# A change to a kernel

A Trainium2 kernel in Tile for eight cores. Each change is traced through the code before it is run; then its result is given, and at the end why.

## The inputs

From the reference program:

~~~python
kernel_name = 'mk_xattn_ffn_d1_seqx_r4_db638b'
~~~

The reference program's inputs, by name, type and shape, before any split over the cores:

~~~text
x: bfloat16 [16, 256, 256]
ctx_1024: bfloat16 [16, 256, 256]
L0_xattn_igate_kernel: bfloat16 [768, 8]
L0_xattn_igate_bias: bfloat16 [8]
L0_xattn_fgate_kernel: bfloat16 [768, 8]
L0_xattn_fgate_bias: bfloat16 [8]
L0_xattn_outnorm_weight: bfloat16 [8, 32]
L0_ffn_w12: bfloat16 [8, 1024, 256]
L0_ffn_w3: bfloat16 [8, 256, 512]
L0_ffn_gate_w: bfloat16 [8, 256]
~~~

## The kernel

This version passes the check below. Parts that the changes do not touch are left out, as marked.

~~~python
import math
from contextlib import ExitStack
import concourse.bass as bass
import concourse.tile as tile
from concourse import mybir
from concourse.libnrt import PhysicalAddress, get_dma_mask_from_physical, logical_to_physical_core_id
BF = mybir.dt.bfloat16
F32 = mybir.dt.float32
U32 = mybir.dt.uint32
I32 = mybir.dt.int32
ALU = mybir.AluOpType
ACT = mybir.ActivationFunctionType
AX = mybir.AxisListType
ENG = mybir.EngineType
GROUPS = [list(range(8))]
MESH = ("core_a", "core_b", "hbm")
C = 64
# ... lines 18 to 24 left out
def kernel(tc, ins, outs):
    nc = tc.nc
    V, S, G, T = nc.vector, nc.scalar, nc.gpsimd, nc.tensor
# ... lines 28 to 31 left out
    with (
        tc.sbuf_pool(name="const", bufs=1) as cp,
        tc.sbuf_pool(name="work", bufs=2) as wp,
        tc.psum_pool(name="psA", bufs=2) as psA,
        tc.psum_pool(name="psB", bufs=2) as psB,
        tc.psum_pool(name="psH", bufs=1) as psH,
        tc.psum_pool(name="psM", bufs=1) as psM,
        ExitStack() as stack,
    ):
        x_sb = cp.tile([128, 4, 256], BF, name="x_sb")
        c_sb = cp.tile([128, 4, 256], BF, name="c_sb")
        wraw = cp.tile([128, 2, 6, 8], BF, name="wraw")
        w12_sb = cp.tile([128, 8, 256], BF, name="w12_sb")
        w3_sb = cp.tile([128, 2, 512], BF, name="w3_sb")
        braw = cp.tile([48, 1], BF, name="braw")
        ow_sb = cp.tile([128, 256], BF, name="ow_sb")
        gw_sb = cp.tile([8, 256], BF, name="gw_sb")
        nc.sync.dma_start(out=x_sb[:], in_=x[:, :, :].rearrange("b (s p) d -> p (b s) d", p=128))
        nc.scalar.dma_start(out=c_sb[:], in_=ctx[:, :, :].rearrange("b (s p) d -> p (b s) d", p=128))
        nc.sync.dma_start(out=wraw[:, 0], in_=ins[pre + "fgate_kernel"][:, :].rearrange("(k p) n -> p k n", p=128))
        nc.sync.dma_start(out=wraw[:, 1], in_=ins[pre + "igate_kernel"][:, :].rearrange("(k p) n -> p k n", p=128))
        G.memset(braw[:], 0.0)
        for b in range(2):
            for r0, nm in ((0, "fgate_bias"), (32, "igate_bias")):
                nc.scalar.dma_start(
                    out=braw[r0 + 8 * b : r0 + 8 * b + 8, 0:1], in_=ins[pre + nm][:].rearrange("(n o) -> n o", o=1)
                )
        nc.sync.dma_start(out=w12_sb[:], in_=ins["L0_ffn_w12"][0, :, :].rearrange("(j p) d -> p j d", p=128))
        nc.sync.dma_start(out=w3_sb[:], in_=ins["L0_ffn_w3"][0, :, :].rearrange("(j p) d -> p j d", p=128))
        nc.sync.dma_start(out=gw_sb[:], in_=ins["L0_ffn_gate_w"][:, :])
        nc.sync.dma_start(
            out=ow_sb[:], in_=ins[pre + "outnorm_weight"][:, :].rearrange("h d -> (h d)").partition_broadcast(128)
        )
        S.preload_act_table_set("natural_log_exp_and_others")
        dif = cp.tile([128, 128], F32, name="dif")
        iotaC = cp.tile([128, C], BF, name="iotaC")
        iota8 = cp.tile([128, 2, 8], F32, name="iota8")
        d16 = cp.tile([128, 16], F32, name="d16")
        ident = cp.tile([128, 128], BF, name="ident")
        identf = cp.tile([128, 128], F32, name="identf")
        neg = cp.tile([128, 4, 128], BF, name="neg")
        tri = cp.tile([128, 128], BF, name="tri")
        cen = cp.tile([128, 128], BF, name="cen")
        sel16 = cp.tile([48, 16], F32, name="sel16")
        sel = cp.tile([48, 16, 128], BF, name="sel")
        m2 = cp.tile([48, 256], BF, name="m2")
        wz = cp.tile([128, 2, 6, 48], BF, name="wz")
        bias = cp.tile([48, 1], F32, name="bias")
        v1 = cp.tile([128, 4, 8, 33], BF, name="v1")
        cTm = [cp.tile([128, 4, 2, 256], BF, name=f"cTm{b}") for b in range(2)]
        sb_ = [cp.tile([128, 2, 4, 33], BF, name=f"sb{b}") for b in range(2)]
        G.iota(dif[:], [[1, 128]], base=0, channel_multiplier=-1, allow_small_or_imprecise_dtypes=True)
        G.iota(d16[:], [[1, 16]], base=0, channel_multiplier=-1, allow_small_or_imprecise_dtypes=True)
        G.memset(wz[:], 0.0)
        G.memset(cen[:], 0.0)
        for k in range(4):
            G.memset(cen[32 * k : 32 * k + 32, 32 * k : 32 * k + 32], -1.0 / 32.0)
        G.memset(v1[:, :, :, 32:33], 1.0)
        for b in range(2):
            for g in range(2):
                c0 = 32 * g + 8 * b
                G.tensor_copy(wz[:, b, :, c0 : c0 + 8], wraw[:, g])
        G.memset(m2[:], 0.0)
        st6 = cp.tile([128, 4, 6], F32, name="st6")
        mv = cp.tile([128, 4, 2], F32, name="mv")
        lnv = cp.tile([128, 4], F32, name="lnv")
        rs = cp.tile([128, 4], F32, name="rs")
        q_sb = cp.tile([128, 4, 256], BF, name="q_sb")
        cT = [cp.tile([128, 2, 256], BF, name=f"cT{b}") for b in range(2)]
        qT = [cp.tile([128, 2, 256], BF, name=f"qT{b}") for b in range(2)]
        wT = [cp.tile([128, 1024], BF, name=f"wT{k}") for k in range(3)]
        wall = [cp.tile([128, 8, 1024], BF, name=f"wall{k}") for k in range(3)]
        af = cp.tile([16, 256], F32, name="af")
        mf = cp.tile([16, 256], F32, name="mf")
        ef = cp.tile([16, 256], F32, name="ef")
        lf = cp.tile([16, 256], F32, name="lf")
        cs = cp.tile([16, 256], F32, name="cs")
        av = cp.tile([16, 256], F32, name="av")
        mm = cp.tile([16, 256], F32, name="mm")
        rr = cp.tile([16, 4, 128], F32, name="rr")
        aT = cp.tile([128, 2, 16], F32, name="aT")
        wf = cp.tile([128, 4, 16], F32, name="wf")
        def transp(ps, src, b):
            for dt in range(2):
                for st in range(2):
                    T.transpose(ps[:, dt, 128 * st : 128 * st + 128], src[:, 2 * b + st, 128 * dt : 128 * dt + 128], ident[:])
# ... lines 118 to 124 stand in the diff
            for i in range(4):
                V.bn_stats(st6[:, i], x_sb[:, i])
            for i in range(4):
                V.bn_aggr(mv[:, i], st6[:, i])
            S.activation(lnv[:], mv[:, :, 1], ACT.Ln, bias=1e-5)
            S.activation(rs[:], lnv[:], ACT.Exp, scale=-0.5)
            V.tensor_scalar(identf[:], dif[:], 0.0, None, ALU.is_equal)
            V.tensor_scalar(sel16[:], d16[0:48], 0.0, None, ALU.is_equal)
            V.scalar_tensor_tensor(sel16[:], d16[0:48], -32.0, sel16[:], ALU.is_equal, ALU.add)
            pc = [psA.tile([128, 2, 256], BF, name="pm") for _ in range(2)]
            for b in range(2):
                transp(pc[b], c_sb, b)
            for b in range(2):
                S.copy(cT[b][:], pc[b][:])
            for i in range(4):
                V.tensor_scalar(q_sb[:, i], x_sb[:, i], mv[:, i, 0:1], rs[:, i : i + 1], ALU.subtract, ALU.mult)
            gp = psM.tile([48, 256], F32, name="yp")
            n = 0
            for b in range(2):
# ... lines 144 to 154 stand in the diff
            pq_ = [psB.tile([128, 2, 256], BF, name="pq") for _ in range(2)]
            for b in range(2):
                transp(pq_[b], q_sb, b)
            V.tensor_scalar(sel[:], sel16[:].unsqueeze(2).to_broadcast([48, 16, 128]), -1.0, None, ALU.mult)
            S.copy(qT[0][:], pq_[0][:])
            V.tensor_copy(qT[1][:], pq_[1][:])
            pw = psM.tile([128, 1024], BF, name="rt")
            for j in range(8):
                T.transpose(pw[:, 128 * j : 128 * j + 128], w12_sb[:, j, 0:128], ident[:])
            for b in range(2):
                for k in range(2):
                    T.matmul(gp[:], wz[:, b, k], qT[b][:, k], start=False, stop=(n == 11))
                    n += 1
            V.tensor_copy(bias[:], braw[:])
            V.tensor_copy(wT[0][:], pw[:])
            S.activation(af[:], gp[0:16], ACT.Abs, bias=bias[0:16])
            V.tensor_scalar(mf[:], gp[0:16], bias[0:16], 0.0, ALU.add, ALU.min)
            S.activation(ef[:], af[:], ACT.Exp, scale=-1.0)
            S.activation(lf[:], ef[:], ACT.Ln, bias=1.0)
            pw1 = psM.tile([128, 1024], BF, name="rt")
            for j in range(8):
                T.transpose(pw1[:, 128 * j : 128 * j + 128], w12_sb[:, j, 128:256], ident[:])
            V.tensor_copy(wT[1][:], pw1[:])
            V.tensor_tensor_scan(cs[:], mf[:], lf[:], 0.0, ALU.add, ALU.subtract)
# ... lines 179 to 185 stand in the diff
                    T.transpose(pw2[:, 256 * ht + 128 * j : 256 * ht + 128 * j + 128], w3_sb[:, j, 128 * ht : 128 * ht + 128], ident[:])
            S.copy(wT[2][:], pw2[:])
            V.tensor_copy(m2[0:16], mm[:])
            V.tensor_tensor(m2[32:48], mm[:], m2[0:16], ALU.subtract)
            M0 = mm[:, 127:128]
            V.tensor_scalar(rr[:, 0], av[:, 0:128], M0, HL, ALU.subtract, ALU.subtract)
            V.tensor_scalar(rr[:, 1], mm[:, 128:256], -1.0, M0, ALU.mult, ALU.add)
            V.scalar_tensor_tensor(rr[:, 2:4].rearrange("p a c -> p (a c)"), mm[:], -1.0, cs[:], ALU.mult, ALU.subtract)
            tps = psM.tile([128, 6, 16], F32, name="yp")
            for st in range(2):
                T.transpose(tps[:, st], av[:, 128 * st : 128 * st + 128], identf[0:16, 0:16])
            for st in range(4):
                T.transpose(tps[:, 2 + st], rr[:, st], identf[0:16, 0:16])
            V.tensor_scalar(aT[:], tps[:, 0:2], -HL, None, ALU.add)
            S.activation(wf[:], tps[:, 2:6], ACT.Exp)
            V.tensor_scalar(wf[:, 2:4], wf[:, 2:4], 4e12, None, ALU.min)
        for k in range(4):
            G.tensor_scalar(neg[:, k], dif[:], 0.0, -1e30, ALU.is_lt, ALU.mult)
        masked_keys(0)
        G.memset(cTm[1][:], 0.0)
        o_sb = [cp.tile([128, 2, 256], BF, name=f"o_sb{b}") for b in range(2)]
        oall = [cp.tile([128, 8, 512], BF, name=f"oall{b}") for b in range(2)]
        cc = stack.enter_context(
            tc.collective(replica_groups=GROUPS, shared_outs=[w[:] for w in wall] + [o[:] for o in oall], sems=5)
        )
        for k in range(3):
            inc = cc.remote_dma_broadcast_einops(wall[k][:], wT[k][:], remote_sem=cc.sems[k], repeat="R p f -> S p R f")
            cc.wait_inc(cc.sems[k], inc, acquire=[wall[k][:]])
        masked_keys(1)
        for b in range(2):
            G.memset(sb_[b][:], 0.0)
        G.tensor_scalar(tri[:], dif[:], 0.0, None, ALU.is_gt)
        G.iota(iotaC[:], [[1, C]], base=-256, channel_multiplier=0, allow_small_or_imprecise_dtypes=True)
        G.iota(iota8[:, 0], [[1, 8]], base=0, channel_multiplier=0, allow_small_or_imprecise_dtypes=True)
        G.iota(
            iota8[:, 1].rearrange("p (a j) -> p a j", j=2), [[2, 4], [-1, 2]], base=1, channel_multiplier=0,
            allow_small_or_imprecise_dtypes=True,
        )
        x1 = cp.tile([128, 4, 256], F32, name="x1")
        xln = cp.tile([128, 4, 256], BF, name="xln")
        gwT = cp.tile([128, 2, 8], F32, name="gwT")
        Gb = [cp.tile([128, 2, 8, C], BF, name=f"Gb{b}") for b in range(2)]
        Gw = [cp.tile([128, 2, 8, C], BF, name=f"Gw{b}") for b in range(2)]
        GT = [cp.tile([128, 2, 4, 128], BF, name=f"GT{b}") for b in range(2)]
        def rsqrt_dve(name, v, shape):
            y = wp.tile(shape, F32, name=name + "y")
            t = wp.tile(shape, F32, name=name + "t")
            yi = y[:].bitcast(I32)
            V.tensor_scalar(yi, v[:].bitcast(I32), 1, None, ALU.logical_shift_right)
            V.tensor_scalar(yi, yi, -1.0, float(0x5F3759DF), ALU.mult, ALU.add)
            for _ in range(3):
                V.tensor_tensor(t[:], y[:], y[:], ALU.mult)
# ... lines 238 to 460 stand in the diff
            for arm in tc.SwitchCoreId([ENG.Pool], n=256):
                rank = arm.logical % 8
                first = arm.logical - rank
                dst = phys(first, arm)
                pa = PhysicalAddress.from_phys(dst)
                cc.remote_dma(
                    oall[b][:, rank], o_sb[b][:].rearrange("p i d -> p (i d)"),
                    remote_sem=cc.sems[3 + b], pid=pa.pnc, routing_id=pa.rid,
                    dma_engine_mask=get_dma_mask_from_physical(arm.pa.phys, dst),
                )
                if rank == 0:
                    inc = sum(bin(get_dma_mask_from_physical(phys(first + r, arm), dst)).count("1") for r in range(8))
                    cc.wait_inc(cc.sems[3 + b], inc, acquire=[oall[b][:]])
            ov = out[:, :, :].rearrange("(r b) (s p) d -> p r b s d", b=2, p=128)
# ... lines 475 to 487 stand in the diff
~~~

## The check

Each version is built for the chip and then run in the instruction-level simulator with its race detector on. The run must end, and the outputs must be finite and agree with the reference within bounds. A version can fail by a data race, a semaphore race, a deadlock, NaN or inf, wrong values, a read of memory that it has not written, or a refusal by the build. The simulator fills memory that was never written with NaN and refuses most reads of bytes that still belong to an earlier tile. Tile gives a tile its slot at its first write; tiles of one tag take their slots in the order in which the code first writes them, while other ready work may be reordered; a deadlock over slots is found when the kernel is built.

## Change 1, to the kernel above

~~~diff
--- before.py
+++ after.py
@@ -118,7 +118,8 @@
         def masked_keys(b):
             for k in range(4):
                 G.tensor_copy(cTm[b][32 * k : 32 * k + 32, k], cT[b][32 * k : 32 * k + 32])
-        with tc.manual_schedule(engines={ENG.DVE, ENG.PE, ENG.Activation}):
+        stack.enter_context(tc.manual_schedule(engines={ENG.DVE, ENG.PE, ENG.Activation}))
+        if True:
             V.tensor_scalar(ident[:], dif[:], 0.0, None, ALU.is_equal)
             V.memset(cTm[0][:], 0.0)
             V.tensor_tensor(cen[:], cen[:], ident[:], ALU.add)
@@ -144,11 +145,11 @@
                 for k in range(2, 6):
                     T.matmul(gp[:], wz[:, b, k], cT[b][:, k % 2], start=(n == 0), stop=False)
                     n += 1
-            vp = psH.tile([128, 4, 256], F32, name="H")
+            vp = [psH.tile([128, 2, 256], F32, name=f"H{k}") for k in range(2)]
             for i in range(4):
                 for dt in range(2):
                     T.matmul(
-                        vp[:, i, 128 * dt : 128 * dt + 128],
+                        vp[i // 2][:, i % 2, 128 * dt : 128 * dt + 128],
                         cT[i // 2][:, dt, 128 * (i % 2) : 128 * (i % 2) + 128],
                         cen[:], start=True, stop=True,
                     )
@@ -179,7 +180,7 @@
             V.scalar_tensor_tensor(av[:], gp[32:48], bias[32:48], cs[:], ALU.add, ALU.subtract)
             V.tensor_tensor_scan(mm[:], av[:], av[:], -3.0e38, ALU.max, ALU.max)
             for j in range(2):
-                S.copy(v1[:, 2 * j : 2 * j + 2, :, 0:32], vp[:, 2 * j : 2 * j + 2].rearrange("p i (h d) -> p i h d", h=8))
+                S.copy(v1[:, 2 * j : 2 * j + 2, :, 0:32], vp[j][:].rearrange("p i (h d) -> p i h d", h=8))
             pw2 = psM.tile([128, 1024], BF, name="rt")
             for ht in range(4):
                 for j in range(2):
@@ -238,223 +239,233 @@
                 V.scalar_tensor_tensor(t[:], t[:], -0.5, v[:], ALU.mult, ALU.mult)
                 V.scalar_tensor_tensor(y[:], t[:], 1.5, y[:], ALU.add, ALU.mult)
             return y
-        def state(b):
-            v1s = wp.tile([128, 8, 33], BF, name="v1s")
-            V.tensor_tensor(v1s[:], v1[:, 2 * b], wf[:, 0, 8 * b : 8 * b + 8].unsqueeze(2).to_broadcast([128, 8, 33]), ALU.mult)
-            sp = psM.tile([128, 2, 4, 33], F32, name="yp")
-            for dt in range(2):
-                T.matmul(sp[:, dt], c_sb[:, 2 * b, 128 * dt : 128 * dt + 128], v1s[:, 4 * dt : 4 * dt + 4], start=True, stop=True)
-            for k in range(4):
-                r = slice(32 * k, 32 * k + 32)
-                if k % 2:
-                    S.copy(sb_[b][r, :, k], sp[r, :, k])
-                else:
-                    V.tensor_copy(sb_[b][r, :, k], sp[r, :, k])
-            hp = psM.tile([128, 8, 33], F32, name="yp")
-            for dt in range(2):
-                T.matmul(hp[:, 4 * dt : 4 * dt + 4], qT[b][:, dt, 128:256], sb_[b][:, dt], start=True, stop=True)
-            hs = wp.tile([128, 8, 33], BF, name="hs")
-            V.tensor_tensor(hs[:], hp[:], wf[:, 1, 8 * b : 8 * b + 8].unsqueeze(2).to_broadcast([128, 8, 33]), ALU.mult)
-            return hs
-        def attention(b):
-            H = psH.tile([128, 2, 8, 64], F32, name="H")
-            hs = None
-            for p in range(4):
-                pm = psA.tile([128, 2, 256], F32, name="pm")
-                pq = psB.tile([128, 2, 256], F32, name="pq")
-                D = wp.tile([128, 2, 256], BF, name="D")
-                Cm = wp.tile([128, 2, 256], BF, name="Cm")
-                for j in range(2):
-                    T.matmul(pm[:, j], sel[:, 8 * b + 2 * p + j], m2[:], start=(j == 0), stop=False, skip_group_check=True)
-                T.matmul(pm[:].rearrange("p j c -> p (j c)"), ident[:], neg[:], start=False, stop=True, skip_group_check=True)
-                for j in range(2):
-                    h = 2 * p + j
-                    for t in range(2):
-                        sl = slice(128 * t, 128 * t + 128)
-                        T.matmul(pq[:, j, sl], cTm[b][:, h % 4, h // 4, sl], qT[b][:, h // 4, sl], start=True, stop=True)
-                for t in range(2):
-                    for j in range(2):
-                        bh = 8 * b + 2 * p + j
-                        sl = slice(128 * t, 128 * t + 128)
-                        S.activation(D[:, j, sl], pm[:, j, sl], ACT.Exp, bias=aT[:, t, bh : bh + 1])
+        class Batch:
+            def __init__(self, b):
+                self.b = b
+                self.Cm, self.H = {}, {}
+            def A(self, g):
+                b, t, k = self.b, g // 2, g % 2
+                sl = slice(128 * t, 128 * t + 128)
+                pm = psA.tile([128, 4, 128], F32, name="pm")
+                pq = psB.tile([128, 4, 128], F32, name="pq")
+                D = wp.tile([128, 4, 128], BF, name="D")
+                Cm = self.Cm[g] = wp.tile([128, 4, 128], BF, name="Cm")
+                for j in range(4):
+                    T.matmul(pm[:, j], sel[:, 8 * b + 4 * k + j], m2[:, sl], start=(j == 0), stop=False, skip_group_check=True)
+                T.matmul(pm[:], ident[:], neg[:], start=False, stop=True, skip_group_check=True)
+                for j in range(4):
+                    T.matmul(pq[:, j], cTm[b][:, j, k, sl], qT[b][:, k, sl], start=True, stop=True)
+                for j in range(4):
+                    bh = 8 * b + 4 * k + j
+                    S.activation(D[:, j], pm[:, j], ACT.Exp, bias=aT[:, t, bh : bh + 1])
                 V.tensor_tensor(Cm[:], D[:], pq[:], ALU.mult)
-                for t in range(2):
-                    for j in range(2):
-                        h = 2 * p + j
-                        T.matmul(
-                            H[:, t, h, 0:33], Cm[:, j, 128 * t : 128 * t + 128], v1[:, 2 * b + t, h],
-                            start=(h == 0), stop=(t == 0), skip_group_check=True,
-                        )
-                if p == 0:
-                    hs = state(b)
-            T.matmul(H[:, 1, :, 0:33], ident[:], hs[:], start=False, stop=True, skip_group_check=True)
-            n = wp.tile([128, 2, 8], F32, name="n")
-            ssq = wp.tile([128, 2, 8], F32, name="ssq")
-            hw = wp.tile([128, 2, 8, 32], F32, name="hw")
-            sq = wp.tile([128, 2, 8, 32], F32, name="sq")
-            S.activation(sq[:], H[:, :, :, 0:32], ACT.Square)
-            V.scalar_tensor_tensor(n[:], H[:, :, :, 32], -1.0, wf[:, 2:4, 8 * b : 8 * b + 8], ALU.mult, ALU.max)
-            V.tensor_tensor(n[:], n[:], H[:, :, :, 32], ALU.max)
-            V.tensor_scalar(n[:], n[:], 1e-6, 1e-3, ALU.add, ALU.mult)
-            V.tensor_tensor(n[:], n[:], n[:], ALU.mult)
-            V.tensor_reduce(ssq[:], sq[:], AX.X, ALU.add)
-            vr = wp.tile([128, 2, 8], F32, name="vr")
-            V.scalar_tensor_tensor(vr[:], ssq[:], 1.0 / 32.0, n[:], ALU.mult, ALU.add)
-            V.tensor_tensor(
-                hw[:], H[:, :, :, 0:32],
-                ow_sb[:].rearrange("p (h d) -> p h d", h=8).unsqueeze(1).to_broadcast([128, 2, 8, 32]), ALU.mult,
-            )
-            lv = wp.tile([128, 2, 8], F32, name="lv")
-            rh = wp.tile([128, 2, 8], F32, name="rh")
-            S.activation(lv[:], vr[:], ACT.Ln)
-            S.activation(rh[:], lv[:], ACT.Exp, scale=-0.5)
-            t_ = wp.tile([128, 2, 256], F32, name="t")
-            for st in range(2):
-                i = 2 * b + st
+            def PV(self, g):
+                b, t, k = self.b, g // 2, g % 2
+                if k == 0:
+                    self.H[t] = psH.tile([128, 8, 64], F32, name=f"H{t}")
+                H = self.H[t]
+                for j in range(4):
+                    h = 4 * k + j
+                    T.matmul(H[:, h, 0:33], self.Cm[g][:, j], v1[:, 2 * b + t, h], start=(h == 0), stop=(t == 0), skip_group_check=True)
+            def st1(self):
+                b = self.b
+                self.v1s = wp.tile([128, 8, 33], BF, name="v1s")
                 V.tensor_tensor(
-                    t_[:, st].rearrange("p (h d) -> p h d", h=8), hw[:, st],
-                    rh[:, st].unsqueeze(2).to_broadcast([128, 8, 32]), ALU.mult,
+                    self.v1s[:], v1[:, 2 * b], wf[:, 0, 8 * b : 8 * b + 8].unsqueeze(2).to_broadcast([128, 8, 33]), ALU.mult
                 )
-                V.tensor_tensor(x1[:, i], t_[:, st], x_sb[:, i], ALU.add)
-        def router_weights():
-            gsum = cp.tile([8, 1], F32, name="gsum")
-            V.tensor_reduce(gsum[:], gw_sb[:], AX.X, ALU.add)
-            gwc = cp.tile([8, 256], F32, name="gwc")
-            V.scalar_tensor_tensor(gwc[:], gsum[:].to_broadcast([8, 256]), -1.0 / 256.0, gw_sb[:], ALU.mult, ALU.add)
-            gps2 = psM.tile([128, 2, 8], F32, name="rt")
-            for dt in range(2):
-                T.transpose(gps2[:, dt], gwc[:, 128 * dt : 128 * dt + 128], identf[0:8, 0:8])
-            V.tensor_copy(gwT[:], gps2[:])
-        def router(b):
-            xb = x1[:, 2 * b : 2 * b + 2]
-            xps = psM.tile([128, 2, 2, 128], F32, name="rt")
-            for st in range(2):
+            def st2(self):
+                b = self.b
+                sp = psM.tile([128, 2, 4, 33], F32, name="yp")
                 for dt in range(2):
-                    T.transpose(xps[:, st, dt], xb[:, st, 128 * dt : 128 * dt + 128], identf[:])
-            xT = wp.tile([128, 2, 2, 128], F32, name="xT")
-            S.copy(xT[:], xps[:])
-            sps = psM.tile([128, 2, 8], F32, name="rt")
-            for st in range(2):
+                    T.matmul(
+                        sp[:, dt], c_sb[:, 2 * b, 128 * dt : 128 * dt + 128], self.v1s[:, 4 * dt : 4 * dt + 4], start=True, stop=True
+                    )
+                for k in range(4):
+                    r = slice(32 * k, 32 * k + 32)
+                    if k % 2:
+                        S.copy(sb_[b][r, :, k], sp[r, :, k])
+                    else:
+                        V.tensor_copy(sb_[b][r, :, k], sp[r, :, k])
+            def st3(self):
+                b = self.b
+                hp = psM.tile([128, 8, 33], F32, name="yp")
                 for dt in range(2):
-                    T.matmul(sps[:, st], xT[:, st, dt], gwT[:, dt], start=(dt == 0), stop=(dt == 1))
-            s6 = wp.tile([128, 2, 6], F32, name="s6")
-            mv2 = wp.tile([128, 2, 2], F32, name="mv2")
-            for st in range(2):
-                V.bn_stats(s6[:, st], xb[:, st])
-            for st in range(2):
-                V.bn_aggr(mv2[:, st], s6[:, st])
-            if b == 0:
-                lv2 = wp.tile([128, 2], F32, name="lv2")
-                S.activation(lv2[:], mv2[:, :, 1], ACT.Ln, bias=1e-5)
-                rs2 = wp.tile([128, 2], F32, name="rs2")
-                S.activation(rs2[:], lv2[:], ACT.Exp, scale=-0.5)
-            else:
-                ve = wp.tile([128, 2], F32, name="ve")
-                V.tensor_scalar(ve[:], mv2[:, :, 1], 1e-5, None, ALU.add)
-                rs2 = rsqrt_dve("rs2", ve, [128, 2])
-            for st in range(2):
-                V.tensor_scalar(xln[:, 2 * b + st], xb[:, st], mv2[:, st, 0:1], rs2[:, st : st + 1], ALU.subtract, ALU.mult)
-            mx = wp.tile([128, 2, 8], F32, name="mx")
-            ix = wp.tile([128, 2, 8], U32, name="ix")
-            sc = wp.tile([128, 2, 8], F32, name="sc")
-            V.tensor_copy(sc[:], sps[:])
-            for st in range(2):
-                V.max(mx[:, st], sc[:, st])
-            for st in range(2):
-                V.max_index(ix[:, st], mx[:, st], sc[:, st])
-            ixf = wp.tile([128, 2, 2], F32, name="ixf")
-            V.tensor_copy(ixf[:], ix[:, :, 0:2])
-            mk = wp.tile([128, 2, 2, 8], F32, name="mk")
-            V.tensor_tensor(
-                mk[:],
-                iota8[:].unsqueeze(2).to_broadcast([128, 2, 2, 8]),
-                ixf[:].unsqueeze(3).to_broadcast([128, 2, 2, 8]),
-                ALU.is_equal,
-            )
-            msk = wp.tile([128, 2, 8], BF, name="msk")
-            V.tensor_tensor(msk[:], mk[:, :, 0], mk[:, :, 1], ALU.add)
-            pps = psM.tile([128, 2, 8], F32, name="rt")
-            T.matmul(pps[:], tri[:], msk[:], start=True, stop=True)
-            dd = wp.tile([128, 2], F32, name="dd")
-            V.tensor_tensor(dd[:], mx[:, :, 1], mx[:, :, 0], ALU.subtract)
-            V.tensor_tensor(dd[:], dd[:], rs2[:], ALU.mult)
-            pp = wp.tile([128, 2, 2], F32, name="pp")
-            if b == 0:
-                ee = wp.tile([128, 2], F32, name="ee")
-                S.activation(ee[:], dd[:], ACT.Exp)
-                dn = wp.tile([128, 2], F32, name="dn")
-                V.tensor_scalar(dn[:], ee[:], 1.0, None, ALU.add)
-            else:
-                th = wp.tile([128, 2], F32, name="th")
-                S.activation(th[:], dd[:], ACT.Tanh, scale=0.5)
-            posm = wp.tile([128, 2, 8], F32, name="posm")
-            V.scalar_tensor_tensor(posm[:], msk[:], -256.0, pps[:], ALU.mult, ALU.add)
-            for st in range(2):
+                    T.matmul(hp[:, 4 * dt : 4 * dt + 4], qT[b][:, dt, 128:256], sb_[b][:, dt], start=True, stop=True)
+                self.hs = wp.tile([128, 8, 33], BF, name="hs")
                 V.tensor_tensor(
-                    Gb[b][:, st],
-                    iotaC[:].unsqueeze(1).to_broadcast([128, 8, C]),
-                    posm[:, st].unsqueeze(2).to_broadcast([128, 8, C]),
+                    self.hs[:], hp[:], wf[:, 1, 8 * b : 8 * b + 8].unsqueeze(2).to_broadcast([128, 8, 33]), ALU.mult
+                )
+            def st4(self):
+                T.matmul(self.H[1][:, :, 0:33], ident[:], self.hs[:], start=False, stop=True, skip_group_check=True)
+            def T1(self, t):
+                b, H = self.b, self.H[t]
+                n = wp.tile([128, 8], F32, name="n")
+                ssq = wp.tile([128, 8], F32, name="ssq")
+                sq = wp.tile([128, 8, 32], F32, name="sq")
+                self.hw = wp.tile([128, 8, 32], F32, name="hw")
+                self.vr = wp.tile([128, 8], F32, name="vr")
+                S.activation(sq[:], H[:, :, 0:32], ACT.Square)
+                V.scalar_tensor_tensor(n[:], H[:, :, 32], -1.0, wf[:, 2 + t, 8 * b : 8 * b + 8], ALU.mult, ALU.max)
+                V.tensor_tensor(n[:], n[:], H[:, :, 32], ALU.max)
+                V.tensor_scalar(n[:], n[:], 1e-6, 1e-3, ALU.add, ALU.mult)
+                V.tensor_tensor(n[:], n[:], n[:], ALU.mult)
+                V.tensor_reduce(ssq[:], sq[:], AX.X, ALU.add)
+                V.scalar_tensor_tensor(self.vr[:], ssq[:], 1.0 / 32.0, n[:], ALU.mult, ALU.add)
+                V.tensor_tensor(self.hw[:], H[:, :, 0:32], ow_sb[:].rearrange("p (h d) -> p h d", h=8), ALU.mult)
+            def T2(self, t):
+                i = 2 * self.b + t
+                lv = wp.tile([128, 8], F32, name="lv")
+                rh = wp.tile([128, 8], F32, name="rh")
+                t_ = wp.tile([128, 256], F32, name="t")
+                S.activation(lv[:], self.vr[:], ACT.Ln)
+                S.activation(rh[:], lv[:], ACT.Exp, scale=-0.5)
+                V.tensor_tensor(
+                    t_[:].rearrange("p (h d) -> p h d", h=8), self.hw[:], rh[:].unsqueeze(2).to_broadcast([128, 8, 32]), ALU.mult
+                )
+                V.tensor_tensor(x1[:, i], t_[:], x_sb[:, i], ALU.add)
+            def R1(self, t):
+                b, i = self.b, 2 * self.b + t
+                if t == 0:
+                    self.rt = psM.tile([128, 2, 256], F32, name="rt")
+                    self.s6 = wp.tile([128, 2, 6], F32, name="s6")
+                    self.mv2 = wp.tile([128, 2, 2], F32, name="mv2")
+                    self.mx = wp.tile([128, 2, 8], F32, name="mx")
+                    self.ix = wp.tile([128, 2, 8], U32, name="ix")
+                    self.xT = wp.tile([128, 2, 2, 128], F32, name="xT")
+                for dt in range(2):
+                    T.transpose(self.rt[:, t, 128 * dt : 128 * dt + 128], x1[:, i, 128 * dt : 128 * dt + 128], identf[:])
+                S.copy(self.xT[:, t].rearrange("p a c -> p (a c)"), self.rt[:, t])
+                V.bn_stats(self.s6[:, t], x1[:, i])
+                V.bn_aggr(self.mv2[:, t], self.s6[:, t])
+            def R2(self, t):
+                sps = self.rt[:, t, 0:8]
+                for dt in range(2):
+                    T.matmul(sps, self.xT[:, t, dt], gwT[:, dt], start=(dt == 0), stop=(dt == 1))
+                V.max(self.mx[:, t], sps)
+                V.max_index(self.ix[:, t], self.mx[:, t], sps)
+            def R3(self):
+                b = self.b
+                self.mk = wp.tile([128, 2, 2, 8], F32, name="mk")
+                V.tensor_tensor(
+                    self.mk[:],
+                    iota8[:].unsqueeze(2).to_broadcast([128, 2, 2, 8]),
+                    self.ix[:, :, 0:2].unsqueeze(3).to_broadcast([128, 2, 2, 8]),
                     ALU.is_equal,
                 )
-            if b == 0:
-                V.reciprocal(pp[:, :, 0], dn[:])
-                V.tensor_tensor(pp[:, :, 1], ee[:], pp[:, :, 0], ALU.mult)
-            else:
-                V.tensor_scalar(pp[:, :, 0], th[:], -0.5, 0.5, ALU.mult, ALU.add)
-                V.tensor_scalar(pp[:, :, 1], th[:], 0.5, 0.5, ALU.mult, ALU.add)
-            tk = wp.tile([128, 2, 2, 8], F32, name="tk")
-            V.tensor_tensor(tk[:], mk[:], pp[:].unsqueeze(3).to_broadcast([128, 2, 2, 8]), ALU.mult)
-            tw = wp.tile([128, 2, 8], BF, name="tw")
-            V.tensor_tensor(tw[:], tk[:, :, 0], tk[:, :, 1], ALU.add)
-            for st in range(2):
-                G.tensor_tensor(Gw[b][:, st], Gb[b][:, st], tw[:, st].unsqueeze(2).to_broadcast([128, 8, C]), ALU.mult)
-            gtp = psM.tile([128, 2, 4, 128], BF, name="rt")
-            for st in range(2):
-                for p in range(4):
-                    T.transpose(gtp[:, st, p], Gw[b][:, st, 2 * p : 2 * p + 2].rearrange("p e c -> p (e c)"), ident[:])
-            V.tensor_copy(GT[b][:], gtp[:])
-        def experts(b):
-            xg = wp.tile([128, 2, 4, 4, C], BF, name="xg")
-            for st in range(2):
-                for dt in range(2):
-                    ps = (psA if dt == 0 else psB).tile([128, 4, 2, C], F32, name="pm" if dt == 0 else "pq")
-                    T.matmul(ps[:], xln[:, 2 * b + st, 128 * dt : 128 * dt + 128], Gb[b][:, st], start=True, stop=True)
-                    if st == 0:
-                        S.copy(xg[:, dt, :, 0:4:3], ps[:])
-                    else:
-                        V.tensor_copy(xg[:, dt, :, 2], ps[:, :, 0])
-                        V.tensor_copy(xg[:, dt, :, 1], ps[:, :, 1])
-            acc = accs[:, b]
-            for p in range(4):
-                yp = psM.tile([128, 2, 256], F32, name="yp")
-                for j in range(2):
-                    e = 2 * p + j
-                    h1 = psA.tile([128, 4, 2 * C], F32, name="pm")
-                    h2 = psB.tile([128, 4, 2 * C], F32, name="pq")
-                    for half, hp in ((0, h1), (1, h2)):
-                        for ht in range(4):
-                            for dt in range(2):
-                                c0 = 512 * half + 128 * ht
-                                T.matmul(
-                                    hp[:, ht], wall[dt][:, e, c0 : c0 + 128],
-                                    xg[:, dt, p, 2 * j : 2 * j + 2].rearrange("p a c -> p (a c)"),
-                                    start=(dt == 0), stop=(dt == 1),
-                                )
-                    sl = wp.tile([128, 4, 2 * C], BF, name="sl")
-                    S.activation(sl[:], h1[:], ACT.Silu)
-                    hid = wp.tile([128, 4, 2 * C], BF, name="hid")
-                    V.tensor_tensor(hid[:], sl[:], h2[:], ALU.mult)
+                msk = self.msk = wp.tile([128, 2, 8], BF, name="msk")
+                V.tensor_tensor(msk[:], self.mk[:, :, 0], self.mk[:, :, 1], ALU.add)
+                self.pps = self.rt[:, 0, 16:32].rearrange("p (a e) -> p a e", a=2)
+                T.matmul(self.pps, tri[:], msk[:], start=True, stop=True)
+            def R4(self):
+                b, mv2 = self.b, self.mv2
+                rs2 = wp.tile([128, 2], F32, name="rs2")
+                if b == 0:
+                    lv2 = wp.tile([128, 2], F32, name="lv2")
+                    S.activation(lv2[:], mv2[:, :, 1], ACT.Ln, bias=1e-5)
+                    S.activation(rs2[:], lv2[:], ACT.Exp, scale=-0.5)
+                else:
+                    ve = wp.tile([128, 2], F32, name="ve")
+                    V.tensor_scalar(ve[:], mv2[:, :, 1], 1e-5, None, ALU.add)
+                    rs2 = rsqrt_dve("rs2", ve, [128, 2])
+                self.rs2 = rs2
+                for t in range(2):
+                    G.tensor_scalar(
+                        xln[:, 2 * b + t], x1[:, 2 * b + t], mv2[:, t, 0:1], rs2[:, t : t + 1], ALU.subtract, ALU.mult
+                    )
+            def R5(self):
+                b = self.b
+                posm = wp.tile([128, 2, 8], F32, name="posm")
+                V.scalar_tensor_tensor(posm[:], self.msk[:], -256.0, self.pps, ALU.mult, ALU.add)
+                for t in range(2):
+                    V.tensor_tensor(
+                        Gb[b][:, t],
+                        iotaC[:].unsqueeze(1).to_broadcast([128, 8, C]),
+                        posm[:, t].unsqueeze(2).to_broadcast([128, 8, C]),
+                        ALU.is_equal,
+                    )
+            def R6(self):
+                b, mx, mk = self.b, self.mx, self.mk
+                dd = wp.tile([128, 2], F32, name="dd")
+                V.tensor_tensor(dd[:], mx[:, :, 1], mx[:, :, 0], ALU.subtract)
+                V.tensor_tensor(dd[:], dd[:], self.rs2[:], ALU.mult)
+                pp = wp.tile([128, 2, 2], F32, name="pp")
+                if b == 0:
+                    ee = wp.tile([128, 2], F32, name="ee")
+                    S.activation(ee[:], dd[:], ACT.Exp)
+                    dn = wp.tile([128, 2], F32, name="dn")
+                    V.tensor_scalar(dn[:], ee[:], 1.0, None, ALU.add)
+                    V.reciprocal(pp[:, :, 0], dn[:])
+                    V.tensor_tensor(pp[:, :, 1], ee[:], pp[:, :, 0], ALU.mult)
+                else:
+                    th = wp.tile([128, 2], F32, name="th")
+                    S.activation(th[:], dd[:], ACT.Tanh, scale=0.5)
+                    V.tensor_scalar(pp[:, :, 0], th[:], -0.5, 0.5, ALU.mult, ALU.add)
+                    V.tensor_scalar(pp[:, :, 1], th[:], 0.5, 0.5, ALU.mult, ALU.add)
+                tk = wp.tile([128, 2, 2, 8], F32, name="tk")
+                V.tensor_tensor(tk[:], mk[:], pp[:].unsqueeze(3).to_broadcast([128, 2, 2, 8]), ALU.mult)
+                tw = wp.tile([128, 2, 8], BF, name="tw")
+                V.tensor_tensor(tw[:], tk[:, :, 0], tk[:, :, 1], ALU.add)
+                for t in range(2):
+                    G.tensor_tensor(Gw[b][:, t], Gb[b][:, t], tw[:, t].unsqueeze(2).to_broadcast([128, 8, C]), ALU.mult)
+            def R7(self):
+                b = self.b
+                gtp = psM.tile([128, 2, 4, 128], BF, name="rt")
+                for t in range(2):
+                    for p in range(4):
+                        T.transpose(gtp[:, t, p], Gw[b][:, t, 2 * p : 2 * p + 2].rearrange("p e c -> p (e c)"), ident[:])
+                S.copy(GT[b][:], gtp[:])
+            def gather(self):
+                b = self.b
+                self.xg = wp.tile([128, 2, 4, 4, C], BF, name="xg")
+                for st in range(2):
+                    for dt in range(2):
+                        ps = (psA if dt == 0 else psB).tile([128, 4, 2, C], F32, name="pm" if dt == 0 else "pq")
+                        T.matmul(ps[:], xln[:, 2 * b + st, 128 * dt : 128 * dt + 128], Gb[b][:, st], start=True, stop=True)
+                        if st == 0:
+                            S.copy(self.xg[:, dt, :, 0:4:3], ps[:])
+                        else:
+                            V.tensor_copy(self.xg[:, dt, :, 2:0:-1], ps[:])
+                self.acc = psH.tile([128, 2, 256], F32, name=f"H{b}")
+                self.hid, self.yp = {}, {}
+            def F1(self, e):
+                p, j = e // 2, e % 2
+                h1 = psA.tile([128, 4, 2 * C], F32, name="pm")
+                h2 = psB.tile([128, 4, 2 * C], F32, name="pq")
+                for half, hp in ((0, h1), (1, h2)):
                     for ht in range(4):
-                        T.matmul(yp[:, j], hid[:, ht], wall[2][:, e, 256 * ht : 256 * ht + 256], start=(ht == 0), stop=(ht == 3))
-                Y = wp.tile([128, 2, 256], BF, name="Y")
-                S.copy(Y[0:64], yp[0:64])
-                V.tensor_copy(Y[64:128, 1], yp[64:128, 0])
-                V.tensor_copy(Y[64:128, 0], yp[64:128, 1])
+                        for dt in range(2):
+                            c0 = 512 * half + 128 * ht
+                            T.matmul(
+                                hp[:, ht], wall[dt][:, e, c0 : c0 + 128],
+                                self.xg[:, dt, p, 2 * j : 2 * j + 2].rearrange("p a c -> p (a c)"),
+                                start=(dt == 0), stop=(dt == 1),
+                            )
+                sl = wp.tile([128, 4, 2 * C], BF, name="sl")
+                S.activation(sl[:], h1[:], ACT.Silu)
+                self.hid[e] = wp.tile([128, 4, 2 * C], BF, name="hid")
+                V.tensor_tensor(self.hid[e][:], sl[:], h2[:], ALU.mult)
+            def F2(self, e):
+                p, j = e // 2, e % 2
+                if j == 0:
+                    self.yp[p] = psM.tile([128, 2, 256], F32, name="yp")
+                yp = self.yp[p]
+                for ht in range(4):
+                    T.matmul(
+                        yp[:, j], self.hid[e][:, ht], wall[2][:, e, 256 * ht : 256 * ht + 256], start=(ht == 0), stop=(ht == 3)
+                    )
+                if j == 1:
+                    self.Y = wp.tile([128, 2, 256], BF, name="Y")
+                    S.copy(self.Y[0:64], yp[0:64])
+                    V.tensor_copy(self.Y[64:128, 1::-1], yp[64:128])
+            def F3(self, p):
                 for st in range(2):
                     T.matmul(
-                        acc[:, st], GT[b][:, st, p], Y[:, st], start=(p == 0 and st == 0), stop=(p == 3), skip_group_check=True
+                        self.acc[:, st], GT[self.b][:, st, p], self.Y[:, st],
+                        start=(p == 0 and st == 0), stop=(p == 3), skip_group_check=True,
                     )
-            V.tensor_tensor(o_sb[b][:], x1[:, 2 * b : 2 * b + 2], acc[:], ALU.add)
+            def F4(self):
+                b = self.b
+                V.tensor_tensor(o_sb[b][:], x1[:, 2 * b : 2 * b + 2], self.acc[:], ALU.add)
         pid = nc.sync.partition_id()
         def send(b):
             phys = lambda lg, arm: logical_to_physical_core_id(lg, arm.node_id_4, trn_type="TRN2")
@@ -475,13 +486,99 @@
             with tc.If(pid == 0):
                 for r in range(8):
                     nc.sync.dma_start(out=ov[:, r, b], in_=oall[b][:, r].rearrange("p (i d) -> p i d", i=2))
-        router_weights()
-        attention(0)
-        router(0)
-        attention(1)
-        router(1)
-        accs = psH.tile([128, 2, 2, 256], F32, name="H")
-        experts(0)
-        send(0)
-        experts(1)
-        send(1)
+        X, Z = Batch(0), Batch(1)
+        if True:
+            gsum = cp.tile([8, 1], F32, name="gsum")
+            gwc = cp.tile([8, 256], F32, name="gwc")
+            X.A(0)
+            X.st1()
+            X.A(1)
+            X.st2()
+            X.PV(0)
+            X.A(2)
+            X.st3()
+            X.PV(1)
+            X.T1(0)
+            X.A(3)
+            X.PV(2)
+            X.T2(0)
+            V.tensor_reduce(gsum[:], gw_sb[:], AX.X, ALU.add)
+            V.scalar_tensor_tensor(gwc[:], gsum[:].to_broadcast([8, 256]), -1.0 / 256.0, gw_sb[:], ALU.mult, ALU.add)
+            Z.A(0)
+            X.PV(3)
+            X.st4()
+            X.T1(1)
+            gps2 = psM.tile([128, 2, 8], F32, name="yp")
+            for dt in range(2):
+                T.transpose(gps2[:, dt], gwc[:, 128 * dt : 128 * dt + 128], identf[0:8, 0:8])
+            V.tensor_copy(gwT[:], gps2[:])
+            X.R1(0)
+            X.T2(1)
+            Z.A(1)
+            X.R2(0)
+            X.R1(1)
+            Z.st1()
+            Z.PV(0)
+            X.R2(1)
+            Z.A(2)
+            X.R3()
+            X.R4()
+            X.R5()
+            Z.st2()
+            Z.PV(1)
+            X.R6()
+            Z.st3()
+            Z.A(3)
+            Z.T1(0)
+            Z.PV(2)
+            Z.PV(3)
+            Z.st4()
+            Z.T2(0)
+            X.gather()
+            Z.T1(1)
+            Z.T2(1)
+            X.F1(0)
+            X.R7()
+            Z.R1(0)
+            X.F1(1)
+            Z.R1(1)
+            X.F2(0)
+            Z.R2(0)
+            Z.R2(1)
+            X.F1(2)
+            X.F2(1)
+            Z.R3()
+            X.F1(3)
+            X.F3(0)
+            X.F2(2)
+            Z.R4()
+            Z.R5()
+            X.F1(4)
+            X.F2(3)
+            Z.R6()
+            X.F1(5)
+            X.F3(1)
+            X.F2(4)
+            X.F1(6)
+            X.F2(5)
+            Z.R7()
+            X.F1(7)
+            X.F3(2)
+            X.F2(6)
+            Z.gather()
+            X.F2(7)
+            Z.F1(0)
+            X.F3(3)
+            X.F4()
+            send(0)
+            Z.F1(1)
+            Z.F2(0)
+            for e in range(2, 8):
+                Z.F1(e)
+                if e % 2 == 1:
+                    Z.F3((e - 3) // 2)
+                Z.F2(e - 1)
+            Z.F2(7)
+            Z.F3(3)
+            Z.F4()
+            send(1)
~~~

### Trace

1. The hunks, in order:
   - `manual_schedule` for DVE, PE and Activation moves into `stack`, so it stays open to the end and now covers `tc.collective`, both sends and all later compute.
   - `vp` becomes two one-bank tiles, tags H0 and H1.
   - The `v1` copy reads `vp[j]`.
   - The functions become class `Batch`. `A`/`PV` work per half t and head group k on pm, pq, D, Cm, H0 and H1. `st1`–`st4` use v1s, yp and hs. `R1`–`R7` share one "rt" bank for transposes, scores and prefix sums, and `xln` moves to Pool. `gather`/`F1`–`F4` use reversed slices, and acc goes to tag `H{b}`.
   - The tail becomes a hand-written interleaving of X (b=0) and Z (b=1).

2. PSUM space. psA holds 2 banks, psB 2, and psM has tags yp and rt for 2. H0 and H1 are each 2×256×4 or 8×64×4 = 2048 bytes, so 2. The total is 8, as when H was a single 4096-byte tile. Every new psM tile is at most 2048 bytes. SBUF growth is small: D, Cm, hw and sq stay the same or shrink, and `xg` keeps its 4096 bytes per slot.

3. Does the mask arithmetic in `A` survive the new split? pm is [128,4,128]. `start=(j == 0)` clears the bank's bits, j=1..3 overwrite, and `T.matmul(pm[:], ident[:], neg[:]...)` adds over 512 columns. `neg` has four identical copies, as needed. For g=0, t=0 and heads are 0..3; for g=3, t=1 and heads are 4..7. The index `cTm[b][:, j, k, sl]` is the old `h % 4, h // 4` with h=4k+j, and `sel` uses 8b+4k+j. All match.

4. H accumulation. PV(0) starts H0 at h=0 only, and PV(1) has h=4..7 without start, so bits are clear and it overwrites. PV(2) and PV(3) do the same in H1, and `st4` adds hs on columns 0:33. That order is X.PV(2), X.PV(3), X.st4, X.T1(1). Each of the 33 columns has its bits set by then, so st4 accumulates.

5. Could H slots form a cycle? H0's first-write order is vp[0], X.H0, Z.H0, X.acc. Readers finish first: the `v1` copy, X.T1(0) before Z.PV(0), and Z.T1(0) before X.F3(0). H1's order is vp[1], X.H1, Z.H1, Z.acc. X.T1(1) precedes Z.PV(2), and Z.T1(1) precedes Z.F3(0). No cycle arises.

6. Cm has two slots.
   - X0 and X1 fill them. X.PV(0) precedes X.A(2), X.PV(1) precedes X.A(3), and X.PV(2) precedes Z.A(0).
   - X.PV(3) precedes Z.A(1), Z.PV(0) precedes Z.A(2), and Z.PV(1) precedes Z.A(3). Each third tile finds an earlier release.
   - hid: F1(2) follows F2(0), F1(7) follows F2(5), Z.F1(0) follows X.F2(6), and Z.F1(1) follows X.F2(7). In the loop, e=2 needs Z.F2(0) and e=7 needs Z.F2(5), issued at e=6.

7. psM has one slot per tag.
   - yp: gp, tps, X.sp, X.hp, gps2, Z.sp, Z.hp, then the expert tiles. Each has its readers in the same method, or, for experts, in F2(odd) before the next F2(even).
   - rt: pw, pw1, pw2, X.rt (last read in X.R5), X.gtp in X.R7, Z.rt from Z.R1(0) (last read in Z.R5), Z.gtp. X.R7 stands before Z.R1(0), and Z.R5 before Z.R7. Every release precedes its reuse in program order on the three fixed engines.

8. Does sharing the rt bank destroy data? R1(t) fills columns of half t, and `S.copy(self.xT...)` reads them before R2 overwrites 0:8 of that half. Scores start and finish in two matmuls with nothing between them in the bank. X.R1(1) writes the other half while `V.max` may still be reading half 0; Tile's bank tracking orders two engines on one bank. `pps` takes columns 16:32 of half 0 with start. That clears bits but no data, and its input `msk` depends on both `max_index` results. Values stand.

9. Operand checks.
   - `V.max` and `max_index` take scores from PSUM, which VectorE reads; the match pair's inputs are exempt from the one-PSUM-input limit.
   - `mk` compares fp32 iota with U32 indices. The Trainium skill says integer operands are converted, exact below 2^24; indices are 0..7.
   - xln on Pool reads only SBUF (x1, mv2, rs2), and both pointer scalars are fp32.
   - T1 and `posm` have only one PSUM input in each tensor instruction.

10. The reversed writes: `2:0:-1` names slots 2, 1, and `ps` supplies 0, 1, as in the two removed copies. `1::-1` on a size-2 dimension names 1, 0, giving Y[1]=yp[0] and Y[0]=yp[1]. A negative element step on a free dimension is expressible in hardware (backwards VectorE steps have been measured). Whether the slice syntax is accepted is not printed, so a small build risk stays open.

11. Python rebinding of attributes.
    - `self.hw` and `self.vr` are replaced by T1(1) only after T2(0), for both batches.
    - `self.Y`: X.F3(0) follows F2(1) and precedes F2(3); X.F3(1) lies between F2(3) and F2(5); X.F3(2) between F2(5) and F2(7). In Z, e=3 runs F3(0) before Z.F2(3), e=5 runs F3(1) and e=7 runs F3(2). Each uses its own pair.
    - In R4 for b=1, the first `rs2` tile is dropped unwritten and replaced by the rsqrt result. With no write it takes no slot, and nobody reads it.

12. Producers before readers. x1 halves come from T2(t) before R1(t). gwT is filled before X.R2(0). Gb from X.R5 and xln from X.R4 precede X.gather. X.R6 (Gw) precedes X.R7, and GT precedes X.F3(0). Z.R7 precedes Z.F3(0). F4 precedes each send.

13. Does the wider manual schedule wedge against Pool or the sends? The fixed engines follow one program order. Pool's masks, xln and Gw depend only on earlier work, and the wall waits depend on wT, copied well before. SwitchCoreId names Pool, and the If holds only sync DMAs; neither pins DVE, PE or Activation. `stack` closes the collective before the schedule, so the nesting is proper. How the builder treats these blocks under a manual schedule is not shown.

14. Weighing: no certain fault was found. Slots, bits, indices and attribute lifetimes agree in every trip. The riskiest new access is scores and `pps` overwriting the shared rt bank, closed by `S.copy(self.xT...)` and by the dependence of `msk` on both index reads. The remaining doubt is a builder refusal over reversed slices or control flow inside the schedule. The forecast is a pass.

Verdict before the run: it passes the check (chance of passing: 72 in 100).

### Result

The version passed the check.

## Why change 1 passed

A near version deadlocked:

~~~text
concourse.bass_interp.DeadlockException: Deadlock detected!
Tile rt_790 (needed by I-791, InstMatmult from kernel.py::414) is waiting for a slot of tag 'rt' (without tag= or offset=, a tile's tag is its name) of pool 'psM' (bufs=1); all of that tag's slots are held by rt_752.
If the tiles on a line above must be live at the same time, raise bufs= for their tag or give some of them another tag.
Core 0, ins I-792, InstMatmult from kernel.py::414 deadlocked waiting for instruction I-791, InstMatmult from kernel.py::414 to start in instruction I-792
[cut]
~~~

From that version to this one:

~~~diff
--- before.py
+++ after.py
@@ -119,5 +119,6 @@
             for k in range(4):
                 G.tensor_copy(cTm[b][32 * k : 32 * k + 32, k], cT[b][32 * k : 32 * k + 32])
-        with tc.manual_schedule(engines={ENG.DVE, ENG.PE, ENG.Activation}):
+        stack.enter_context(tc.manual_schedule(engines={ENG.DVE, ENG.PE, ENG.Activation}))
+        if True:
             V.tensor_scalar(ident[:], dif[:], 0.0, None, ALU.is_equal)
             V.memset(cTm[0][:], 0.0)
@@ -487,5 +488,5 @@
                     nc.sync.dma_start(out=ov[:, r, b], in_=oall[b][:, r].rearrange("p (i d) -> p i d", i=2))
         X, Z = Batch(0), Batch(1)
-        with tc.manual_schedule(engines={ENG.DVE, ENG.PE, ENG.Activation}):
+        if True:
             gsum = cp.tile([8, 1], F32, name="gsum")
             gwc = cp.tile([8, 256], F32, name="gwc")
@@ -538,8 +539,8 @@
             Z.T2(1)
             X.F1(0)
+            X.R7()
             Z.R1(0)
             X.F1(1)
             Z.R1(1)
-            X.R7()
             X.F2(0)
             Z.R2(0)
~~~

The easiest place to break was tag 'rt' of `psM`, opened with `bufs=1`: one slot serves pw, pw1 and pw2, and then `self.rt` and `gtp` of both batches. `manual_schedule` keeps PE in written order, so a tile needing the slot must not stand ahead of the instructions that free it.

Here `X.R7()` comes straight after `X.F1(0)` and before `Z.R1(0)`. X's `self.rt` was last read in `X.R5()`, so `gtp` gets the slot, and `S.copy(GT[b][:], gtp[:])` ends its use. Only then does `Z.R1(0)` write Z's `self.rt`, which lives until `Z.R5()`.

The near version had `X.R7()` after `Z.R1(1)`. Z's `self.rt` then held the only slot, while its remaining PE users, `Z.R2(0)`, `Z.R2(1)` and the `pps` matmul in `Z.R3()`, stood behind the transposes of `X.R7()`. The message fits: rt_790, needed by I-791, an InstMatmult, waits while all slots are held by rt_752. Line 414 is the `T.transpose` in `R7`: counted from the hunk header it is line 415 in this version, which has one line more above it, so rt_790 is `gtp`. rt_752 is then Z's `self.rt`, the only 'rt' tile first written between `X.R5()` and `X.R7()`. The other lines that differ join two manual schedules into one; the tail stood under one in both versions. The rule comes from the code and that message. The near version never became a program. This version with only `X.R7()` moved back: not run.

The trace in hindsight. The forecast was right. Step 7 decided it: "X.R7 stands before Z.R1(0)" is exactly the order whose reversal deadlocked. The counts hold on recounting: 8 banks, 2048 bytes for `gtp` and for `self.rt`, 4096 bytes for `xg`, and two-slot Cm and hid released in time on every trip, Z.F1(7) after Z.F2(5) included. Step 10's doubt about `2:0:-1` and `1::-1` is settled: the build took them and the values agreed. Step 13 rested on unprinted builder behaviour for `SwitchCoreId` and `tc.If` inside an open manual schedule; the run settles that for this kernel. Neither shows anything about a chip.

To carry over. When work of two batches is interleaved by hand under a fixed engine order, list for each one-slot tag the tiles in first-write order, and check that every use of one tile on that engine stands before the first write of the next.
